# Four-layer vision stack: neighbourhood attention, state-space scan, additive attention, expert mixtures

A Trainium2 kernel in Tile, and a series of changes to it. Each change is traced through the code, then its result is given.

The kernel keeps all images in on-chip tiles `self.X[b]` and takes them through four layers in turn, each with its own SBUF and PSUM pools. Layer 2 walks over pieces `(j, J, q)` of causal additive attention and after each piece runs at most one step from the lists `now`, `later_on` or `behind`; the expert-choice steps of finished images wait in `behind`. A step marked as held lets the next step of `behind` run before `now` or `later_on`, so that a written PSUM tile is read before another `m` tile is asked for. Layer 3 runs attention units indexed by `u` and hangs the other work, the first image's preparation excepted and the last image's expert steps included, in lists `at[u]` that run two units later. TensorE writes PSUM, ScalarE and VectorE read it, Tile orders data through semaphores and slots, and `tc.manual_schedule` in layer 3 keeps four engines in the written order.

## The inputs

The reference program's inputs, by name, type and shape:

~~~text
x: float32 [4, 56, 56, 128]
L0_conv_w_qkv: float32 [128, 384]
L0_conv_b_qkv: float32 [384]
L0_conv_rpb: float32 [4, 13, 13]
L0_conv_w_proj: float32 [128, 128]
L0_conv_b_proj: float32 [128]
L1_conv_in_proj_w: float32 [2, 128, 512]
L1_conv_conv_w: float32 [2, 256, 1, 4]
L1_conv_conv_b: float32 [2, 256]
L1_conv_x_proj_w: float32 [2, 256, 40]
L1_conv_dt_proj_w: float32 [2, 8, 256]
L1_conv_dt_proj_b: float32 [2, 256]
L1_conv_A_log: float32 [2, 256, 16]
L1_conv_D_param: float32 [2, 256]
L1_conv_out_proj_w: float32 [2, 256, 128]
L2_attn_W1: float32 [256, 16]
L2_attn_b1: float32 [16]
L2_attn_w2: float32 [16, 1]
L2_attn_b2: float32 [1]
L2_ffn_gate_w: float32 [64, 128]
L2_ffn_gate_b: float32 [64]
L2_ffn_weight1: float32 [64, 129, 512]
L2_ffn_weight2: float32 [64, 513, 128]
L3_ffn_router_w: float32 [128, 8]
L3_ffn_router_b: float32 [8]
L3_ffn_expert_w: float32 [8, 128, 128]
L3_ffn_expert_b: float32 [8, 128]
~~~

## The kernel

This version passes the check below. Parts that the changes do not touch are left out, as marked.

~~~python
import numpy as np
from contextlib import ExitStack
import concourse.bass as bass
import concourse.tile as tile
from concourse import mybir
from concourse.masks import make_identity
from concourse._compat import with_exitstack
F32 = mybir.dt.float32
AF = mybir.ActivationFunctionType
ALU = mybir.AluOpType
AX = mybir.AxisListType
PSUM = bass.MemoryType.PSUM
DRAM = bass.MemoryType.DRAM
B, HW, C = 4, 56, 128
S = HW * HW
P = 128
TP = 2 * HW
NT = S // TP
TC = 4
CH = TC * TP
NCH = S // CH
SEQ = CH // HW
NH, KW, HD = 4, 7, 32
NB = KW // 2
KR = 2 * KW - 1
NEG = -1.0e30
NL, DI, DS, DR, DC = 2, 256, 16, 8, 4
NHALF = DI // P
DBL = DR + 2 * DS
QG = 4
PAIRS = DI // 16
LONG = 1.0e30
AH = 16
JG = P // AH
NG = TP // JG
QW = 32
WT = 7
HALF = WT * TP // 2
E2, H2, K2 = 64, 512, 8
NHC = H2 // P
EG = 4
E3, K3 = 8, 2
NOTHING = -1.0
# ... lines 44 to 82 left out
class Hybrid:
    def __init__(self, ctx, tc, a, out):
        self.ctx, self.tc, self.nc, self.a, self.out = ctx, tc, tc.nc, a, out
        nc = self.nc
        self.const = ctx.enter_context(tc.tile_pool(name="const", bufs=1))
        self.xres = ctx.enter_context(tc.tile_pool(name="xres", bufs=1))
# ... lines 89 to 95 left out
    def t(self, pool, shape, tag, bufs=None):
        return pool.tile(shape, F32, tag=tag, name=tag, bufs=bufs)
# ... lines 98 to 103 left out
    def load(self, pool, shape, tag, src):
        r = self.t(pool, shape, tag)
        self.nc.sync.dma_start(out=r, in_=src)
        return r
    def copy(self, out, in_):
        self.n_copies += 1
        if self.n_copies % 2:
            self.nc.vector.tensor_copy(out, in_)
        else:
            self.nc.scalar.copy(out, in_)
# ... lines 114 to 167 left out
        def normed(cs):
            for c in cs:
                nc.vector.tensor_scalar(
                    chunk(c), chunk(c), got["mean"], got["r"], op0=ALU.subtract, op1=ALU.mult
                )
# ... lines 173 to 177 left out
    def bias_tables(self, pool, tmp, dr, m):
# ... lines 179 to 192 left out
        def make():
# ... lines 194 to 201 left out
            dtab = dr.tile([NH, KR, HW, HW], F32, name="dtab")
# ... lines 203 to 223 left out
    def window(i):
        return min(max(i - NB, 0), HW - KW)
# ... lines 226 to 263 left out
    def layer0(self):
        nc, a, tc = self.nc, self.a, self.tc
        ET = mybir.EngineType
        with ExitStack() as ctx:
            wp = ctx.enter_context(tc.tile_pool(name="l0_w", bufs=1))
            dr = ctx.enter_context(tc.tile_pool(name="b_dram", bufs=1, space=DRAM))
            big = ctx.enter_context(tc.tile_pool(name="l0_big", bufs=2))
            sm = ctx.enter_context(tc.tile_pool(name="l0_sm", bufs=2))
            ps_s = ctx.enter_context(tc.tile_pool(name="l0_s", bufs=2, space=PSUM))
            ps_o = ctx.enter_context(tc.tile_pool(name="l0_o", bufs=1, space=PSUM))
            ps_m = ctx.enter_context(tc.tile_pool(name="l0_m", bufs=2, space=PSUM))
# ... lines 275 to 298 left out
                def hand_over():
                    steps[-1]()
                    xn[b] = got["xn"].rearrange("p i j -> p (i j)")
                return steps[:-1] + [hand_over]
            def chunk_of(k):
                b, c = chunks[k]
                return xn[b][:, c * CH : (c + 1) * CH]
            def queries(k):
                ps = m()
                nc.tensor.matmul(ps[:, :CH], wqkv[:, 0:C], chunk_of(k), start=True, stop=True)
                q[k] = self.t(sm, [P, CH], "q")
                nc.vector.tensor_scalar(
                    q[k], ps[:, :CH], bqkv[:, 0:1], HD**-0.5, op0=ALU.add, op1=ALU.mult
                )
# ... lines 313 to 344 left out
            def weights(i):
                got, n = parts(i)
                es[i] = e = self.t(sm, [TP, NH, CH], "e", bufs=3)
                for j, s in enumerate(sc.pop(i)):
                    nc.scalar.activation(e[:, 2 * j : 2 * j + 2, :n], s[:TP, :, :n], AF.Exp)
                for eng, h0, h1 in ((nc.vector, 0, 3), (nc.gpsimd, 3, NH)):
                    for _, _, at, part in got:
                        for r, rows, tab in self.bias_slices(tables, chunks[units[i][0]][1], part):
                            p = e[:, h0:h1, at + r * HW : at + (r + rows) * HW]
                            eng.tensor_tensor(
                                p, p, tab[:, h0:h1].rearrange("p h q j -> p h (q j)"), op=ALU.mult
                            )
# ... lines 357 to 376 left out
                def copied():
                    r["o"], r["d"] = self.t(sm, [P, CH], "oT"), self.t(sm, [P, CH], "d")
                    for n, ps in zip("od", out.pop(k)):
                        nc.scalar.copy(r[n], ps[:, :CH])
                    nc.gpsimd.tensor_add(x, x, bproj.unsqueeze(1).to_broadcast([TP, TC, C]))
                def divided(n):
                    own = slice(n * 2 * TP, (n + 1) * 2 * TP)
                    nc.vector.reciprocal(r["d"][:, own], r["d"][:, own])
                    nc.vector.tensor_mul(r["o"][:, own], r["o"][:, own], r["d"][:, own])
# ... lines 386 to 433 left out
    def layer1_weights(self, wp):
# ... lines 435 to 466 left out
        with ExitStack() as ctx:
            tmp = ctx.enter_context(self.tc.tile_pool(name="l1_tmp", bufs=1))
# ... lines 469 to 474 left out
            A = self.load(
# ... lines 476 to 498 left out
    def layer1(self):
        nc, a, tc = self.nc, self.a, self.tc
        ET = mybir.EngineType
        with ExitStack() as ctx:
            wp = ctx.enter_context(tc.tile_pool(name="l1_w", bufs=1))
            w = self.layer1_weights(wp)
            big = ctx.enter_context(tc.tile_pool(name="l1_big", bufs=1))
            sm = ctx.enter_context(tc.tile_pool(name="l1_sm", bufs=2))
            ps_m = ctx.enter_context(tc.tile_pool(name="l1_m", bufs=1, space=PSUM))
            ps_a = ctx.enter_context(tc.tile_pool(name="l1_a", bufs=2, space=PSUM))
            ps_u = ctx.enter_context(tc.tile_pool(name="l1_u", bufs=1, space=PSUM))
            ps_y = ctx.enter_context(tc.tile_pool(name="l1_y", bufs=1, space=PSUM))
# ... lines 511 to 522 left out
            def prepare_image(b):
                got, steps = self.group_norm_steps(b, big, m, w["group"], DC - 1)
                def hand_over():
                    for c in range(NCH):
                        h[b, c, 0] = got["xn"][:, c * SEQ : (c + 1) * SEQ, :]
                def rest():
                    for step in steps[NCH + 2 :]:
                        step()
                    hand_over()
                return steps[: NCH + 2] + [rest]
            def place(p):
                j, i = divmod(p, PAIRS)
                return j, i // 8, i // 2 % 4, i % 2 * 2
# ... lines 536 to 581 left out
            def gate(j, f):
                if f == 0:
                    yg[j] = self.t(sm, [P, NHALF, CH], "yg", bufs=1)
                nc.vector.tensor_mul(yg[j][:, f], py.pop((j, f)), pre[j]["sres"][:, f])
# ... lines 586 to 661 left out
        def conved(f):
            if f == 0:
                r["raw"] = self.t(sm, [P, NHALF, CH], "raw", bufs=1)
            nc.scalar.activation(r["raw"][:, f], ps[0], AF.Identity, bias=w["cb"][:, l, f : f + 1])
        def silu(of, to):
            r[to] = self.t(sm, [P, NHALF, CH], to)
            nc.scalar.activation(r[to], r[of], AF.Silu)
# ... lines 669 to 674 left out
        def dbl():
            r["dbl"] = self.t(sm, [P, CH], "dbl", bufs=1)
            nc.scalar.copy(r["dbl"], ps[0])
        def spread(i):
            own = slice(i * HD, (i + 1) * HD)
            ps[0] = m()[:, :CH]
            nc.tensor.matmul(ps[0], w["dbl"][own, l, :], r["dbl"][own, :], start=True, stop=True)
# ... lines 682 to 688 left out
        def spreaded(i):
            if i == 0:
                r["bc"] = self.t(sm, [P, 2, CH], "bc")
            nc.scalar.copy(r["bc"][:, i], ps[0])
# ... lines 693 to 698 left out
        def low():
            nc.scalar.activation(r["w"], r["w"], AF.Identity, bias=-1.0)
            nc.gpsimd.tensor_sub(r["e"], r["e"], r["w"])
        def log1p():
            nc.gpsimd.tensor_add(r["ln"], r["ln"], r["e"])
        def delta():
            nc.gpsimd.tensor_add(r["delta"], r["delta"], r["ln"])
# ... lines 706 to 719 left out
        def resed(f):
            if f == 0:
                r["raw_res"] = self.t(sm, [P, NHALF, CH], "raw_res", bufs=1)
            nc.scalar.copy(r["raw_res"][:, f], ps[0])
# ... lines 724 to 735 left out
    def layer2_attention(self):
        nc, a, tc = self.nc, self.a, self.tc
        ET = mybir.EngineType
        with ExitStack() as ctx:
            wp = ctx.enter_context(tc.tile_pool(name="l2_w", bufs=1))
# ... lines 741 to 757 left out
            big = ctx.enter_context(tc.tile_pool(name="l2_big", bufs=2))
            sm = ctx.enter_context(tc.tile_pool(name="l2_sm", bufs=2))
            ps_m = ctx.enter_context(tc.tile_pool(name="l2_m", bufs=1, space=PSUM))
            ps_h = ctx.enter_context(tc.tile_pool(name="l2_h", bufs=1, space=PSUM))
            ps_s = ctx.enter_context(tc.tile_pool(name="l2_s", bufs=2, space=PSUM))
            ps_o = ctx.enter_context(tc.tile_pool(name="l2_o", bufs=1, space=PSUM))
# ... lines 764 to 777 left out
            def span(j, J):
                t, n = chunks[order[j][1]]
                return max(J - t, 0) * TP, n * TP
            def halves(lo, hi):
                return [(i // HALF, max(lo - i, 0), HALF) for i in range(0, hi, HALF) if lo < i + HALF]
            def prepare_image(b):
                r = im[b] = {}
                x = self.X[b]
                def stats(t0):
                    if t0 == 0:
                        r["xa"] = self.t(big, [TP, NT, C], "xa")
                        r["mv"] = self.t(sm, [TP, NT, 2], "ln_mv", bufs=1)
                    for t in range(t0, t0 + 2):
                        st = self.t(sm, [TP, nc.vector.BN_STATS_DIM], "ln_st", bufs=4)
                        nc.vector.bn_stats(st, x[:, t, :])
                        nc.vector.bn_aggr(r["mv"][:, t, :], st)
                def root():
                    r["r"] = self.rstd(sm, r["mv"][:, :, 1], [TP, NT], 1e-5, "ln")
                def norm(t0):
                    for t in range(t0, t0 + 2):
                        nc.vector.tensor_scalar(
                            r["xa"][:, t, 0:C], x[:, t, :], r["mv"][:, t, 0:1], r["r"][:, t : t + 1],
                            op0=ALU.subtract, op1=ALU.mult,
                        )
                def turn(c):
                    if c == 0:
                        r["xT"] = self.t(big, [P, S], "xT", bufs=1)
                    self.transposed_chunk(ps_m, "m", r["xa"], c, r["xT"][:, c * CH : (c + 1) * CH])
                def ones():
                    nc.gpsimd.memset(r["xa"][:, :, C - 1 : C], 1.0)
                def keys():
                    ps = m()
                    for j in range(JG):
                        nc.tensor.matmul(
                            ps[:, : S // JG], wg[:, j, :],
                            r["xT"].rearrange("p (g j) -> p g j", j=JG)[:, :, j],
                            start=(j == 0), stop=(j == JG - 1),
                        )
                    r["g"] = self.t(big, [P, S // JG], "g")
                    nc.vector.tensor_scalar(r["g"], ps[:, : S // JG], b1, None, op0=ALU.add)
                bind = lambda f, *args: lambda: f(*args)
                return (
                    [bind(stats, t) for t in range(0, NT, 2)] + [root]
                    + [bind(norm, t) for t in range(0, NT, 2)] + [bind(turn, c) for c in range(NCH)]
                    + [ones, keys]
                )
            def queries(j):
                b, k = order[j]
                t, n = chunks[k]
                fT[j] = self.t(sm, [P, WT * TP], "fT")
                for i, _, w in halves(0, n * TP):
                    ps = m()[:, :w]
                    at = t * TP + i * HALF
                    nc.tensor.matmul(
                        ps, wf.rearrange("p j a -> p (j a)"), im[b]["xT"][:, at : at + w],
                        start=True, stop=True,
                    )
                    nc.vector.tensor_copy(fT[j][:, i * HALF : i * HALF + w], ps)
            def groups(q):
                return [(blk, TC * blk + q) for blk in range(4) if TC * blk + q < NG]
# ... lines 838 to 847 left out
            def tangents(i):
                j, J, q = pieces[i]
                lo, hi = span(j, J)
                own = th[i][:, 0 : len(groups(q)), lo:hi]
                nc.scalar.activation(own, own, AF.Tanh)
# ... lines 853 to 866 left out
            def weights(j, J):
                e = es[j, J] = self.t(sm, [TP, WT * TP], "e")
                s = ps.pop((j, J))[:TP, :, :HALF]
                lo = span(j, J)[0]
                if lo == 0:
                    nc.scalar.activation(e.rearrange("p (h q) -> p h q", h=2), s, AF.Exp, bias=b2)
                else:
                    for h, at, end in halves(*span(j, J)):
                        nc.scalar.activation(
                            e[:, h * HALF + at : h * HALF + end], s[:, h, at:end], AF.Exp, bias=b2
                        )
                if J >= chunks[order[j][1]][0]:
                    nc.gpsimd.tensor_mul(e[:, lo : lo + TP], e[:, lo : lo + TP], later)
            def weighted(j, J):
                b, k = order[j]
                t, n = chunks[k]
                if J == 0:
                    po[j] = self.t(ps_o, [P, 2, 512], "o")
                e = es.pop((j, J))
                for h, lo, hi in halves(*span(j, J)):
                    nc.tensor.matmul(
                        po[j][:, h, lo:hi], im[b]["xa"][:, J, :], e[:, h * HALF + lo : h * HALF + hi],
                        start=(J == 0), stop=(J == t + ((h + 1) * HALF - 1) // TP),
                    )
            def attended(j):
                b, k = order[j]
                t, n = chunks[k]
                oT = {}
                def copied(h):
                    if h == 0:
                        oT[0] = self.t(sm, [P, WT * TP], "oT", bufs=1)
                    nc.vector.tensor_copy(oT[0][:, h * HALF : (h + 1) * HALF], po[j][:, h, :HALF])
                def added(s):
                    self.attended_tiles(
                        b, t + s, min(2, n - s), oT[0][:, s * TP :], 1e-10, back, sm, ps_m, "m"
                    )
                bind = lambda f, *args: lambda: f(*args)
                return [bind(copied, h) for h in range(2)] + [bind(added, s) for s in range(0, n, 2)]
            for step in prepare_image(0):
                step()
            queries(0)
            now, later_on, behind, held = [], [], [], False
            first = {}
            for i, (j, J, q) in enumerate(pieces):
                first.setdefault(j, i)
            def add_ahead(i):
                if i < len(pieces):
                    j = pieces[i][0]
                    if i == first[j] and j not in fT:
                        while later_on:
                            later_on.pop(0)()
                        queries(j)
                    adds(i)
            add_ahead(0)
            add_ahead(1)
            for i, (j, J, q) in enumerate(pieces):
                add_ahead(i + 2)
                tangents(i)
                scores(i)
                before = pieces[i - TC][:2] if i >= TC else None
                if before and q == 0:
                    weights(*before)
                if before and q == 1:
                    weighted(*before)
                    if before[0] != j:
                        now += attended(before[0])
                if J == 2 and q == 0 and j + 1 < len(order):
                    if order[j + 1][1]:
                        now.append(lambda j=j: queries(j + 1))
                    else:
                        later_on += prepare_image(order[j + 1][0])
                        later_on.append(lambda j=j: queries(j + 1))
                b, k = order[j]
                if k == 0 and J == 2 and q == 0 and b:
                    behind += self.choose_steps(
                        b - 1, self.f2_pooled[:, :, b - 1], self.w2, pools, root
                    )
                    if b == B - 1:
                        behind += self.experts2_steps(
                            range(B - 1), self.f2_pooled, self.w2, pools, 3, lambda: None
                        )
                if now and not held:
                    now.pop(0)()
                elif later_on and q % 2 and not held:
                    later_on.pop(0)()
                elif behind:
                    step = behind.pop(0)
                    step()
                    held = step.holds
            j, J, _ = pieces[-1]
            weights(j, J)
            weighted(j, J)
            for step in behind + now + attended(j):
                step()
    def attended_tiles(self, b, t, n, oT, eps, back, sm, psum, tag):
        nc = self.nc
        ps = self.t(psum, [P, 512], tag)[:TP, : 2 * (C + 1)].rearrange("p (k c) -> p k c", k=2)
        for k in range(n):
            nc.tensor.matmul(ps[:, k, :], oT[:, k * TP : (k + 1) * TP], back, start=True, stop=True)
        den = self.t(sm, [TP, 2], "den", bufs=4)[:, :n]
        nc.vector.tensor_scalar(den, ps[:, :n, C], eps, None, op0=ALU.add)
        nc.vector.reciprocal(den, den)
        for k in range(n):
            x = self.X[b][:, t + k, :]
            nc.vector.scalar_tensor_tensor(
                x, ps[:, k, :C], den[:, k : k + 1], x, op0=ALU.mult, op1=ALU.add
            )
    def experts2_weights(self, wp, m):
        nc, a = self.nc, self.a
        w = {}
        gw = self.load(wp, [E2, C], "gw", a["L2_ffn_gate_w"])
        w["gb"] = self.load(wp, [E2, 1], "gb", a["L2_ffn_gate_b"].unsqueeze(1))
        w["sel"] = self.load(wp, [P, B, 2, E2], "sel", a["k_sel"].rearrange("p (b g e) -> p b g e", b=B, g=2))
        w["b2"] = self.t(wp, [P, 2, C], "b2_rows")
        for g in range(2):
            own = slice(32 * g, 32 * (g + 1))
            for i in range(B):
                nc.sync.dma_start(out=w["b2"][i : P : B, g, :], in_=a["L2_ffn_weight2"][own, H2, :])
        ps = m()
        nc.tensor.transpose(ps[:, :E2], gw, self.ident[:E2, :E2])
        w["gT"] = self.t(wp, [P, E2], "gwT")
        nc.vector.tensor_copy(w["gT"], ps[:, :E2])
        w["M"] = [self.f2_dram.tile([E2, S], F32, tag=f"M{b}", name=f"M{b}") for b in range(B)]
        return w
    @staticmethod
    def in_line(*stages):
        at, holds = {}, set()
        for s0, stride, fs, *held in stages:
            for i, f in enumerate(fs):
                at.setdefault(s0 + stride * i, []).append(f)
                if held:
                    holds.add(s0 + stride * i)
        def slot(i):
            def run():
                for f in at.get(i, []):
                    f()
            run.holds = i in holds
            return run
        return [slot(i) for i in range(max(at) + 1)]
    def choose_steps(self, b, pooled, w, pools, root):
        nc = self.nc
        wide, sm, m, hold = pools
        x = self.X[b]
        r = {}
        bind = lambda f, *args: lambda: f(*args)
        def stats(t0):
            if t0 == 0:
                r["mv"] = self.t(sm, [TP, NT, 2], "c_mv", bufs=1)
            for t in range(t0, t0 + 4):
                st = self.t(sm, [TP, nc.vector.BN_STATS_DIM], "ln_st", bufs=4)
                nc.vector.bn_stats(st, x[:, t, :])
                nc.vector.bn_aggr(r["mv"][:, t, :], st)
        def rooted():
            r["r"] = root(r["mv"][:, :, 1])
        def norm(c):
            r["xa", c] = xa = self.t(sm, [TP, TC, C], "c_xa", bufs=3)
            for k in range(TC):
                t = TC * c + k
# ... lines 1025 to 1027 left out
                )
        def turn(c):
            r["ps"] = m()
            xa = r.pop(("xa", c))
            for k in range(TC):
                nc.tensor.transpose(
                    r["ps"][:, k * TP : (k + 1) * TP], xa[:, k, :], self.ident[:TP, :TP]
                )
        def turned(c):
            r["xT"] = self.t(sm, [P, CH], "c_xT", bufs=1)
            nc.scalar.copy(r["xT"], r["ps"][:, :CH])
        def logits(c):
            r["pl"] = hold()
            nc.tensor.matmul(r["pl"][:E2, :CH], w["gT"], r["xT"], start=True, stop=True)
        def biased(c):
            if c == 0:
                r["pr"] = self.t(wide, [P, S], "wide")[:E2]
            nc.scalar.activation(
                r["pr"][:, c * CH : (c + 1) * CH], r["pl"][:E2, :CH], AF.Identity, bias=w["gb"]
            )
        def largest():
            r["max"] = self.t(sm, [E2, 1], "c_max", bufs=1)
            nc.vector.tensor_reduce(r["max"], r["pr"], axis=AX.X, op=ALU.max, negate=True)
        def exp():
            r["sum"] = self.t(sm, [E2, 1], "c_sum", bufs=1)
            nc.scalar.activation(r["pr"], r["pr"], AF.Exp, bias=r["max"], accum_out=r["sum"])
        def shares():
            nc.vector.reciprocal(r["sum"], r["sum"])
            nc.vector.tensor_scalar(r["pr"], r["pr"], r["sum"], None, op0=ALU.mult)
        def eight():
            r["top"] = self.t(sm, [E2, K2], "c_top", bufs=1)
            nc.vector.max(r["top"], r["pr"])
        def replaced():
            r["M"] = self.t(wide, [P, S], "wide")[:E2]
            nc.vector.match_replace(
                out=r["M"], in_to_replace=r["top"], in_values=r["pr"], imm_value=0.0
            )
        def left():
            nc.gpsimd.tensor_sub(r["M"], r["pr"], r["M"])
            nc.sync.dma_start(out=w["M"][b], in_=r["M"])
        def turn_places(c):
            r["pm", c] = m().rearrange("p (k e) -> p k e", k=TC)
            for k in range(TC):
                at = (TC * c + k) * TP
                nc.tensor.transpose(
                    r["pm", c][:TP, k, :E2], r["M"][:, at : at + TP], self.ident[:E2, :E2]
                )
        def turned_places(c):
            r["MT", c] = self.t(sm, [TP, TC, E2], "c_MT")
            nc.scalar.copy(r["MT", c], r.pop(("pm", c))[:TP, :, :E2])
        def pool(c):
            if c == 0:
                r["pp"] = hold()
            xa, MT = r.pop(("xa", c)), r.pop(("MT", c))
            for k in range(TC):
                nc.tensor.matmul(
                    r["pp"][:, :E2], xa[:, k, :], MT[:, k, :],
                    start=(c == 0 and k == 0), stop=(c == NCH - 1 and k == TC - 1),
                )
        def pooled_out():
            nc.vector.tensor_copy(pooled, r["pp"][:, :E2])
        over = lambda f: [bind(f, c) for c in range(NCH)]
        first = self.in_line(
            (0, 1, [bind(stats, t) for t in range(0, NT, 4)]), (8, 1, [rooted]),
            (10, 2, over(norm)), (13, 2, over(turn), True), (14, 2, over(turned)),
            (15, 2, over(logits)), (16, 2, over(biased)),
        )
        second = self.in_line(
            (1, 2, [largest, exp, shares, eight]), (8, 1, [replaced]), (9, 1, [left]),
            (10, 2, over(norm)), (13, 2, over(turn_places), True), (14, 2, over(turned_places)),
            (16, 2, over(pool)), (30, 1, [pooled_out]),
        )
        return first + second
    def experts2_steps(self, images, pooled, w, pools, gap, after_gelu):
        nc, a = self.nc, self.a
        wide, sm, m, hold = pools
        n = len(images)
        by_tile = lambda ap: ap.rearrange("p (g j i) b -> p g i j b", g=2, j=4)
        src1 = a["L2_ffn_weight1"].rearrange("(g j i) d h -> g i d j h", g=2, j=4)
        src2 = a["L2_ffn_weight2"].rearrange("(g j i) h o -> g i h j o", g=2, j=4)
        r = {}
        bind = lambda f, *args: lambda: f(*args)
        seq = [(g, which, i) for g in range(2) for which in range(2) for i in range(8)]
        def fetch(s):
            if s >= len(seq):
                return
            g, which, i = seq[s]
            t = r["w", s] = self.t(wide, [P, S], "wide")[:, : 4 * H2]
            if which == 0:
                nc.sync.dma_start(out=t.rearrange("p (j h) -> p j h", j=4), in_=src1[g, i, 0:C])
            else:
                nc.sync.dma_start(
                    out=t.rearrange("p (j k o) -> p j k o", j=4, o=C),
                    in_=src2[g, i, 0:H2].rearrange("(p k) j o -> p j k o", p=P),
# ... lines 1122 to 1138 left out
        def multiply(s):
# ... lines 1140 to 1148 left out
            for k in range(NHC if which else 1):
                for j in range(4):
# ... lines 1151 to 1156 left out
                    else:
                        at = (NHC * j + k) * C
                        nc.tensor.matmul(
                            r["ps"][own, :C], z[:, k, j, :], t[:, at : at + C],
                            start=(i == 0 and k == 0), stop=(i == 7 and k == NHC - 1),
                        )
        def hidden(g):
            nc.vector.tensor_add(r["h"], r["ps"], r["h"])
        def gelu(g):
            nc.scalar.activation(r["h"], r["h"], AF.Gelu)
            after_gelu()
        def turn(g):
            r["ph"] = m().rearrange("p (k r) -> p k r", k=NHC)
            for k in range(NHC):
                nc.tensor.transpose(
                    r["ph"][:, k, :], r["h"].rearrange("r (p k) -> r k p", k=NHC)[:, k, :], self.ident
                )
        def turned(g):
            r["hT"] = self.t(sm, [P, NHC, P], "c_hT", bufs=1)
            nc.scalar.copy(r["hT"], r["ph"])
        def result(g):
            o = r["o", g] = self.t(sm, [P, C], "c_o")
            nc.vector.tensor_add(o, r["ps"][:, :C], w["b2"][:, g, :])
        def by_expert(i):
            r["po"] = hold()
            for g in range(2):
                nc.tensor.matmul(
                    r["po"][:E2, :C], w["sel"][:, i, g, :], r["o", g], start=(g == 0), stop=(g == 1)
                )
            r["M"] = self.t(wide, [P, S], "wide")[:E2]
            nc.sync.dma_start(out=r["M"], in_=w["M"][images[i]])
        def by_expert_out(i):
            r["oe", i] = self.t(sm, [E2, C], "c_oe")
            nc.scalar.copy(r["oe", i], r["po"][:E2, :C])
        def scatter(i, c):
            ps = r["px", i, c] = m().rearrange("p (k c) -> p k c", c=C)
            for k in range(TC):
                at = (TC * c + k) * TP
                nc.tensor.matmul(
                    ps[:TP, k, :], r["M"][:, at : at + TP], r["oe", i], start=True, stop=True
                )
        def scattered(i, c):
            x = self.X[images[i]][:, TC * c : TC * (c + 1), :]
            nc.vector.tensor_add(x, r.pop(("px", i, c))[:TP], x)
        steps = self.in_line((0, 1, [bind(fetch, 0), bind(fetch, 1)]))
        half = len(seq) // 4
        for part in range(4):
            ss = range(part * half, (part + 1) * half)
            both = lambda s: (lambda: (multiply(s), fetch(s + 2)))
            steps += self.in_line(
                (0, gap, [bind(narrow, s) for s in ss]), (gap, gap, [both(s) for s in ss])
            )
            g = part // 2
            if part % 2 == 0:
                steps += self.in_line(
                    (0, 1, [bind(hidden, g), bind(gelu, g)]), (4, 1, [bind(turn, g)], True),
                    (5, 1, [bind(turned, g)]),
                )
            else:
                steps += self.in_line((0, 1, [bind(result, g)]))
        for i in range(n):
            steps += self.in_line(
                (1, 2, [bind(by_expert, i), bind(by_expert_out, i)]),
                (6, 2, [bind(scatter, i, c) for c in range(NCH)], True),
                (7, 2, [bind(scattered, i, c) for c in range(NCH)]),
            )
        return steps
    def layer3(self):
        nc, a, tc = self.nc, self.a, self.tc
        ET = mybir.EngineType
        with ExitStack() as ctx:
            wp = ctx.enter_context(tc.tile_pool(name="l3_w", bufs=1))
            w = {}
# ... lines 1230 to 1232 left out
            w["eb"] = self.load(wp, [E3, C], "eb", a["L3_ffn_expert_b"])
            shift = self.t(wp, [P, 1], "shift")
            nc.vector.memset(shift, SHIFT3)
            w["eps"] = self.t(wp, [TP, 1], "eps3")
            nc.vector.memset(w["eps"], 1e-5)
            back = self.load(wp, [P, P + 1], "back3", a["k_out"])
            big = ctx.enter_context(tc.tile_pool(name="l3_big", bufs=2))
            sm = ctx.enter_context(tc.tile_pool(name="l3_sm", bufs=2))
            ps_q = ctx.enter_context(tc.tile_pool(name="l3_q", bufs=2, space=PSUM))
            ps_o = ctx.enter_context(tc.tile_pool(name="l3_o", bufs=1, space=PSUM))
            ps_m = ctx.enter_context(tc.tile_pool(name="l3_m", bufs=2, space=PSUM))
            ps_h = ctx.enter_context(tc.tile_pool(name="l3_h", bufs=1, space=PSUM))
            ps_e = ctx.enter_context(tc.tile_pool(name="l3_e", bufs=2, space=PSUM))
            ctx.enter_context(
                tc.manual_schedule(engines={ET.PE, ET.Activation, ET.DVE, ET.Pool})
            )
            m = lambda: self.t(ps_m, [P, 512], "m")
            pools = self.f2_wide, self.f2_sm, m, lambda: self.t(ps_h, [P, 512], "h")
            table = lambda: nc.scalar.preload_act_table_set("natural_log_exp_and_others")
            tiles = [(k, min(P, S - k)) for k in range(0, S, P)]
            N = len(tiles)
            units = [(b, c, t) for b in range(B) for c in range(NCH) for t in range(N)]
            xT, xk, po, es = {}, {}, {}, {}
            def prepare_chunk(b, c):
                def turned(ps):
                    if c == 0:
                        xT[b] = self.t(big, [P, S], "xT")
                        xk[b] = self.t(big, [P, N, C], "xk")
                    nc.scalar.copy(xT[b][:, c * CH : (c + 1) * CH], ps[:, :CH])
                def keys():
                    part = [t for t in range(N) if c * CH < sum(tiles[t]) <= (c + 1) * CH]
                    ps = m().rearrange("p (k c) -> p k c", c=C)
                    for i, t in enumerate(part):
                        k, n = tiles[t]
                        nc.tensor.transpose(ps[:n, i, :], xT[b][:, k : k + n], self.ident)
                    n = tiles[part[-1]][1]
                    if n < P and len(part) > 1:
                        nc.vector.tensor_copy(xk[b][:, part[0] : part[-1], :], ps[:, : len(part) - 1, :])
                        nc.vector.tensor_copy(xk[b][:n, part[-1], :], ps[:n, len(part) - 1, :])
                    else:
                        nc.vector.tensor_copy(xk[b][:n, part[0] : part[-1] + 1, :], ps[:n, : len(part), :])
                    nc.gpsimd.memset(xk[b][:, part[0] : part[-1] + 1, C - 1 : C], 1.0)
                return self.normed_chunk(b, c, sm, m, w["eps"], turned) + [(11, keys)]
            def experts_chunk(b, c):
                oT = {}
                def copied():
                    oT[0] = self.t(sm, [P, CH], "oT")
                    ps = po.pop((b, c))
                    nc.vector.tensor_copy(oT[0][:, : 2 * TP], ps[:, : 2 * TP])
                    nc.scalar.copy(oT[0][:, 2 * TP :], ps[:, 2 * TP :])
                def added(s):
                    self.attended_tiles(b, TC * c + s, 2, oT[0][:, s * TP :], 0.0, back, sm, ps_m, "m")
                bind = lambda f, *args: lambda: f(*args)
                return (
                    [(0, copied), (2, bind(added, 0)), (3, bind(added, 2))]
                    + [(k + 4, f) for k, f in self.token_choice(b, c, w, sm, m, ps_e)]
                )
            def weights(b, c, t):
                k, n = tiles[t]
                ps = self.t(ps_q, [P, 512], "q")
                nc.tensor.matmul(
                    ps[:n, :CH], xT[b][:, k : k + n], xT[b][:, c * CH : (c + 1) * CH],
                    start=True, stop=True,
                )
                e = es[b, c, t] = self.t(sm, [P, CH], "e", bufs=4)
                nc.scalar.activation(e[:n], ps[:n, :CH], AF.Exp, bias=shift[:n])
            def weighted(b, c, t):
                if t == 0:
                    po[b, c] = self.t(ps_o, [P, 512], "o")[:, :CH]
                n = tiles[t][1]
                nc.tensor.matmul(
                    po[b, c], xk[b][:n, t, :], es.pop((b, c, t))[:n], start=(t == 0), stop=(t == N - 1)
                )
            table()
            at = {}
            start = [(k + 2 * c, step) for c in range(NCH) for k, step in prepare_chunk(0, c)]
            for _, step in sorted(start, key=lambda x: x[0]):
                step()
            for b in range(B):
                for c in range(NCH):
                    u = (b * NCH + c) * N
                    for k, step in experts_chunk(b, c):
                        at.setdefault(u + N - 1 + k, []).append(step)
                    if b + 1 < B:
                        for k, step in prepare_chunk(b + 1, c):
                            at.setdefault(u + 6 + k, []).append(step)
            def root(var):
                g, q = self.t(sm, [TP, NT], "lr_r", bufs=1), self.t(sm, [TP, NT], "lr_q", bufs=1)
                nc.scalar.activation(g, var, AF.Ln, bias=w["eps"])
                nc.scalar.activation(g, g, AF.Exp, scale=-0.5)
                self.newton(g, q, var)
                return g
            pooled = self.f2_pooled[:, :, B - 1 : B]
            chosen = self.choose_steps(B - 1, pooled[:, :, 0], self.w2, pools, root)
            passed = self.experts2_steps([B - 1], pooled, self.w2, pools, 5, table)
            u, den = 16, 2
            for steps, num in ((chosen, 4), (passed, 2)):
                for n, step in enumerate(steps):
                    at.setdefault(u // den, []).append(step)
                    u += 0 if step.holds else num
            assert u // den < 2 * NCH * N + 6
            for u in range(max(at) + 3):
                if u < len(units):
                    weights(*units[u])
                if 0 <= u - 2 < len(units):
                    weighted(*units[u - 2])
                for step in at.get(u - 2, []):
                    step()
    def newton(self, g, q, var):
        nc = self.nc
        nc.vector.tensor_mul(q, g, g)
        nc.vector.scalar_tensor_tensor(q, var, 1e-5, q, op0=ALU.add, op1=ALU.mult)
        nc.vector.tensor_scalar(q, q, -0.5, 1.5, op0=ALU.mult, op1=ALU.add)
        nc.vector.tensor_mul(g, g, q)
    def normed_chunk(self, b, c, sm, m, eps, turned):
        nc = self.nc
        x = self.X[b]
        r = {}
        def stats():
            r["mv"] = self.t(sm, [TP, TC, 2], "lc_mv", bufs=4)
            for k in range(TC):
                st = self.t(sm, [TP, nc.vector.BN_STATS_DIM], "ln_st", bufs=4)
                nc.vector.bn_stats(st, x[:, TC * c + k, :])
                nc.vector.bn_aggr(r["mv"][:, k, :], st)
        def root():
            r["r"] = g = self.t(sm, [TP, TC], "lc_r", bufs=4)
            nc.scalar.activation(g, r["mv"][:, :, 1], AF.Ln, bias=eps)
            nc.scalar.activation(g, g, AF.Exp, scale=-0.5)
        def newton():
            self.newton(r["r"], self.t(sm, [TP, TC], "lc_q"), r["mv"][:, :, 1])
        def norm():
            r["xa"] = self.t(sm, [TP, TC, C], "lc_xa", bufs=4)
            for k in range(TC):
# ... lines 1366 to 1368 left out
                )
        def turn():
            r["ps"] = ps = m()
            for k in range(TC):
# ... lines 1373 to 1378 left out
    def token_choice(self, b, c, w, sm, m, ps_e):
# ... lines 1380 to 1383 left out
        r = {}
        def turned(ps):
            r["xT"] = self.t(sm, [P, CH], "f_xT")
            nc.scalar.copy(r["xT"], ps[:, :CH])
# ... lines 1388 to 1404 left out
        def exp():
            nc.scalar.activation(r["p8"], r["p8"], AF.Exp)
# ... lines 1407 to 1427 left out
        def turned_gate():
            r["gT"] = self.t(sm, [E3, CH], "gT")
            nc.scalar.copy(r["gT"], r["pg"][:E3, :CH])
# ... lines 1431 to 1437 left out
        def experts(k):
            x = x4[:, k, :]
            for e0 in range(0, E3, 4):
# ... lines 1441 to 1445 left out
                for e in range(4):
                    nc.vector.scalar_tensor_tensor(
                        x, pe[:TP, e, :], r["gate"][:, k, e0 + e : e0 + e + 1], x,
                        op0=ALU.mult, op1=ALU.add,
                    )
        def store():
            dst = self.out[b].rearrange("h w c -> (h w) c").rearrange("(t p) c -> p t c", p=TP)
            nc.sync.dma_start(out=dst[:, TC * c : TC * (c + 1), :], in_=x4)
        bind = lambda f, *args: lambda: f(*args)
        return (
            self.normed_chunk(b, c, sm, m, w["eps"], turned)
            + [(10, route), (12, exp), (13, choose), (18, turn_gate), (19, turned_gate), (21, biases)]
            + [(21 + 2 * k, bind(experts, k)) for k in range(TC)] + [(21 + 2 * TC, store)]
        )
@with_exitstack
def tile_hybrid(ctx, tc, a, out):
    k = Hybrid(ctx, tc, a, out)
    k.layer0()
    k.layer1()
    k.f2_w = ctx.enter_context(tc.tile_pool(name="f2_w", bufs=1))
    k.f2_wide = ctx.enter_context(tc.tile_pool(name="f2_wide", bufs=2))
    k.f2_sm = ctx.enter_context(tc.tile_pool(name="f2_sm", bufs=2))
    k.f2_dram = ctx.enter_context(tc.tile_pool(name="f2_dram", bufs=1, space=DRAM))
    k.f2_pooled = k.t(k.f2_w, [P, E2, B], "pooled")
    k.layer2_attention()
    k.layer3()
_INS = [
    "x", "L0_conv_w_qkv", "L0_conv_b_qkv", "L0_conv_rpb", "L0_conv_w_proj", "L0_conv_b_proj",
    "L1_conv_in_proj_w", "L1_conv_conv_w", "L1_conv_conv_b", "L1_conv_x_proj_w", "L1_conv_dt_proj_w",
    "L1_conv_dt_proj_b", "L1_conv_A_log", "L1_conv_D_param", "L1_conv_out_proj_w", "L2_attn_W1",
    "L2_attn_b1", "L2_attn_w2", "L2_attn_b2", "L2_ffn_gate_w", "L2_ffn_gate_b", "L2_ffn_weight1",
    "L2_ffn_weight2", "L3_ffn_router_w", "L3_ffn_router_b", "L3_ffn_expert_w", "L3_ffn_expert_b",
]
def kernel(**inputs):
    import concourse.bacc as bacc
    from concourse.bass_utils import run_bass_kernel_spmd
    nc = bacc.Bacc("TRN2", target_bir_lowering=False, num_devices=1)
    arrays, aps = {}, {}
    for name, v in [(n, inputs[n]) for n in _INS] + list(host_constants().items()):
        v = np.ascontiguousarray(v)
        arrays[f"in_{name}"] = v
        aps[name] = nc.dram_tensor(
            f"in_{name}", v.shape, mybir.dt.from_np(v.dtype), kind="ExternalInput"
        ).ap()
    out = nc.dram_tensor("out_0", (B, HW, HW, C), F32, kind="ExternalOutput").ap()
    with tile.TileContext(nc) as tc:
        tile_hybrid(tc, aps, out)
    r = run_bass_kernel_spmd(nc, [arrays], core_ids=[0])
    return r.results[0]["out_0"]
~~~

## The check

Each version is built for the chip and then run in the instruction-level simulator with its race detector on. The run must end, and the outputs must be finite and agree with the reference within bounds. A version can fail by a data race (a PSUM bank conflict among them), a semaphore race, a deadlock, NaN or inf, wrong values, a read of memory that it has not written, or a refusal by the build. The simulator fills memory that was never written with NaN and refuses most reads of bytes that still belong to an earlier tile. Tile gives a tile its slot at its first write; tiles of one tag take their slots in the order in which the code first writes them, while other ready work may be reordered; a deadlock over slots is found when the kernel is built.

## Change 1, to the kernel above

~~~diff
--- before.py
+++ after.py
@@ -1178,7 +1178,7 @@
             o = r["o", g] = self.t(sm, [P, C], "c_o")
             nc.vector.tensor_add(o, r["ps"][:, :C], w["b2"][:, g, :])
         def by_expert(i):
-            r["po"] = hold()
+            r["po"] = m()
             for g in range(2):
                 nc.tensor.matmul(
                     r["po"][:E2, :C], w["sel"][:, i, g, :], r["o", g], start=(g == 0), stop=(g == 1)
@@ -1208,10 +1208,7 @@
             )
             g = part // 2
             if part % 2 == 0:
-                steps += self.in_line(
-                    (0, 1, [bind(hidden, g), bind(gelu, g)]), (4, 1, [bind(turn, g)], True),
-                    (5, 1, [bind(turned, g)]),
-                )
+                steps += self.in_line((0, 1, [bind(hidden, g), bind(gelu, g)]), (4, 2, [bind(turn, g), bind(turned, g)]))
             else:
                 steps += self.in_line((0, 1, [bind(result, g)]))
         for i in range(n):
~~~

The change takes `by_expert`'s PSUM tile from `m()` instead of `hold()`, and places `turn` and `turned` two steps apart without the held mark. Two things are to be checked: whether `turned` can free `r["ph"]` in layer 2's single `ps_m` slot whatever `m` tiles are written in between, and whether `by_expert_out` can likewise free `r["po"]`.

Layer 2 pops at most one step per piece, `now` before `behind` unless the last `behind` step was held. `weighted` starts at `J == 0` and ends at `t + 6`, with four `q` per `J`, so an image's chunks take 28, 56, 84 and 112 pieces. In image `B - 1`, counted from its first piece, `now` is refilled at 1, 8, 29, 36, 85, 92 and 169 and is empty from 175 on; `later_on` gets nothing. The 60 `choose_steps` slots begin at piece 9. `turn` and `turned` then fall at 114 and 116 for `g = 0` and at 178 and 180 for `g = 1`. The slot between them is empty, and no `queries` or `added` step lies there. `nc.scalar.copy(r["hT"], r["ph"])` is written before any further `m` tile and frees the slot.

`by_expert` comes at pieces 208, 228 and 248, and `by_expert_out` two pieces later with an empty slot between. Its copy reads `r["po"]` three steps before the first `scatter` asks for an `m` tile. In `layer3`, `ps_m` has two slots, so a waiting `r["ph"]` or `r["po"]` leaves one. The pairs stand in lists 147 and 149, 237 and 239, and 283 and 285. No `added`, `keys` or `turn_gate` falls between, and the two `normed_chunk` turns in each round of 25 lists are three lists apart, so one slot is enough.

Verdict: it passes the check.

Result: the version passed the check.

## Change 2, to the kernel above

~~~diff
--- before.py
+++ after.py
@@ -1217,7 +1217,7 @@
         for i in range(n):
             steps += self.in_line(
                 (1, 2, [bind(by_expert, i), bind(by_expert_out, i)]),
-                (6, 2, [bind(scatter, i, c) for c in range(NCH)], True),
+                (6, 2, [bind(scatter, i, c) for c in range(NCH)]),
                 (7, 2, [bind(scattered, i, c) for c in range(NCH)]),
             )
         return steps
@@ -1239,8 +1239,8 @@
             big = ctx.enter_context(tc.tile_pool(name="l3_big", bufs=2))
             sm = ctx.enter_context(tc.tile_pool(name="l3_sm", bufs=2))
             ps_q = ctx.enter_context(tc.tile_pool(name="l3_q", bufs=2, space=PSUM))
-            ps_o = ctx.enter_context(tc.tile_pool(name="l3_o", bufs=1, space=PSUM))
-            ps_m = ctx.enter_context(tc.tile_pool(name="l3_m", bufs=2, space=PSUM))
+            ps_o = ctx.enter_context(tc.tile_pool(name="l3_o", bufs=2, space=PSUM))
+            ps_m = ctx.enter_context(tc.tile_pool(name="l3_m", bufs=1, space=PSUM))
             ps_h = ctx.enter_context(tc.tile_pool(name="l3_h", bufs=1, space=PSUM))
             ps_e = ctx.enter_context(tc.tile_pool(name="l3_e", bufs=2, space=PSUM))
             ctx.enter_context(
~~~

The change removes the held mark from `scatter` and, in `layer3`, gives `ps_o` two buffers and `ps_m` one. Two things are to be checked: whether `scattered` can free `r["px", i, c]` in layer 2 whatever steps run between it and `scatter`, and whether in `layer3` every `m` tile's reader can run before the next `m` tile needs the one `ps_m` slot.

In layer 2 an image has 28 + 56 + 84 + 112 pieces. In image `B - 1`, `now` is last refilled at piece 169 and empty from 175. The first `scatter` is popped at 211, so each `scattered` follows on the next piece with no `m` tile between. This place holds.

In `layer3` each list `at[u]` holds the chunk steps first, then `chosen`. With `u, den = 16, 2` and `num` 4, `turn(c)` stands at 34 + 2c, and `turned(c)` shares its list because a held step adds 0. `normed_chunk`'s `r["ps"] = ps = m()` and `turn_gate`'s `r["pg"]` wait for ScalarE copies; `turn_gate` of chunk (0, 0) is at 24 + 4 + 18 = 46, beside `turn(6)`, and `turned_gate` at 47.

`turn`'s transposes need the one slot. It returns with the chunk's later copy. ScalarE, a strict FIFO by the Trainium skill's PSUM page, first has `turned`'s copy, which waits for those transposes: a deadlock at the first such list. `scatter(6)` at 296, between `turn_gate` at 296 and `turned_gate` at 297 of a later chunk, is a second circle, reached later.

Verdict: it deadlocks.

Result: the version deadlocked.

~~~text
DeadlockException: Deadlock detected!
Tile c_h_45137 (needed by I-45138, InstDMACopy from kernel.py::1147) is waiting for a slot of tag 'c_h' (without tag= or offset=, a tile's tag is its name) of pool 'f2_sm' (bufs=1); all of that tag's slots are held by c_h_43806.
Tile m_42747 (needed by I-42748, InstMatmult from kernel.py::1033) is waiting for a slot of tag 'm' (without tag= or offset=, a tile's tag is its name) of pool 'l3_m' (bufs=1); all of that tag's slots are held by m_42742.
Tile c_xa_42781 (needed by I-42782, InstTensorScalarPtr from kernel.py::1025) is waiting for a slot of tag 'c_xa' (without tag= or offset=, a tile's tag is its name) of pool 'f2_sm' (bufs=3); all of that tag's slots are held by c_xa_42676, c_xa_42712, c_xa_42754.
[cut]
~~~

## Change 3, to the kernel above

~~~diff
--- before.py
+++ after.py
@@ -1217,7 +1217,7 @@
         for i in range(n):
             steps += self.in_line(
                 (1, 2, [bind(by_expert, i), bind(by_expert_out, i)]),
-                (6, 2, [bind(scatter, i, c) for c in range(NCH)], True),
+                (6, 2, [bind(scatter, i, c) for c in range(NCH)]),
                 (7, 2, [bind(scattered, i, c) for c in range(NCH)]),
             )
         return steps
@@ -1239,8 +1239,8 @@
             big = ctx.enter_context(tc.tile_pool(name="l3_big", bufs=2))
             sm = ctx.enter_context(tc.tile_pool(name="l3_sm", bufs=2))
             ps_q = ctx.enter_context(tc.tile_pool(name="l3_q", bufs=2, space=PSUM))
-            ps_o = ctx.enter_context(tc.tile_pool(name="l3_o", bufs=1, space=PSUM))
-            ps_m = ctx.enter_context(tc.tile_pool(name="l3_m", bufs=2, space=PSUM))
+            ps_o = ctx.enter_context(tc.tile_pool(name="l3_o", bufs=2, space=PSUM))
+            ps_m = ctx.enter_context(tc.tile_pool(name="l3_m", bufs=1, space=PSUM))
             ps_h = ctx.enter_context(tc.tile_pool(name="l3_h", bufs=1, space=PSUM))
             ps_e = ctx.enter_context(tc.tile_pool(name="l3_e", bufs=2, space=PSUM))
             ctx.enter_context(
@@ -1277,9 +1277,7 @@
                 oT = {}
                 def copied():
                     oT[0] = self.t(sm, [P, CH], "oT")
-                    ps = po.pop((b, c))
-                    nc.vector.tensor_copy(oT[0][:, : 2 * TP], ps[:, : 2 * TP])
-                    nc.scalar.copy(oT[0][:, 2 * TP :], ps[:, 2 * TP :])
+                    nc.vector.tensor_copy(oT[0], po.pop((b, c)))
                 def added(s):
                     self.attended_tiles(b, TC * c + s, 2, oT[0][:, s * TP :], 0.0, back, sm, ps_m, "m")
                 bind = lambda f, *args: lambda: f(*args)
@@ -1325,12 +1323,13 @@
             pooled = self.f2_pooled[:, :, B - 1 : B]
             chosen = self.choose_steps(B - 1, pooled[:, :, 0], self.w2, pools, root)
             passed = self.experts2_steps([B - 1], pooled, self.w2, pools, 5, table)
-            u, den = 16, 2
-            for steps, num in ((chosen, 4), (passed, 2)):
+            u = 8
+            for steps, num, den in ((chosen, 3, 2), (passed, 1, 1)):
                 for n, step in enumerate(steps):
-                    at.setdefault(u // den, []).append(step)
-                    u += 0 if step.holds else num
-            assert u // den < 2 * NCH * N + 6
+                    if step:
+                        at.setdefault(u + n * num // den, []).append(step)
+                u += len(steps) * num // den
+            assert u < (2 * NCH * N + 6), u
             for u in range(max(at) + 3):
                 if u < len(units):
                     weights(*units[u])
~~~

The change unmarks `scatter` as held, gives `ps_o` two buffers and `ps_m` one in `layer3`, copies `po` on one engine, and spaces the `layer3` steps without reading `holds`. Two things are to be checked: whether `layer3`'s `m` tiles can each be freed before the next needs the one slot, and whether layer 2's `scattered` can free `r["px", i, c]` whatever runs in between.

In `layer3` a `chosen` step n now goes to `at[8 + n * 3 // 2]`. `turn(6)` is slot 25 and `turned(6)` slot 26, so they land at 45 and 47. `turn_gate` of chunk (0, 0) is at 24 + 4 + 18 = 46 and `turned_gate` at 47. Each list runs after that iteration's `weights` and `weighted`, and `manual_schedule` keeps the written order.

`turn(6)` takes the one `ps_m` slot for `r["ps"]`. `turn_gate` then asks for an `m` tile, and TensorE stops, since by the Trainium skill's PSUM page its matmuls start in program order. The next `weights` matmul is behind it. ScalarE, a strict FIFO on that page, meets that unit's `AF.Exp` and then `turned_gate`'s copy, both waiting on TensorE. Behind them stands `turned(6)`'s copy, the only reader that frees the slot: one slot, two tiles, a deadlock.

In layer 2, image `B - 1` has no `now` step after piece 174 and its first `scatter` comes at 211, so `scattered` frees each tile. A second circle, `scatter(6)` at 296 between a later chunk's `turn_gate` at 296 and `turned_gate` at 297, comes later.

Verdict: it deadlocks.

Result: the version deadlocked.

~~~text
DeadlockException: Deadlock detected!
Tile c_h_45125 (needed by I-45126, InstDMACopy from kernel.py::1147) is waiting for a slot of tag 'c_h' (without tag= or offset=, a tile's tag is its name) of pool 'f2_sm' (bufs=1); all of that tag's slots are held by c_h_43768.
Tile m_42873 (needed by I-42874, InstMatmult from kernel.py::1424) is waiting for a slot of tag 'm' (without tag= or offset=, a tile's tag is its name) of pool 'l3_m' (bufs=1); all of that tag's slots are held by m_42861.
If the tiles on a line above must be live at the same time, raise bufs= for their tag or give some of them another tag.
  line 1490, in kernel: with tile.TileContext(nc) as tc:
~~~
